# A change to a kernel

A Trainium2 kernel in raw Bass. Each change is traced through the code before it is run; then its result is given, and at the end why.

## The inputs

From the reference program:

~~~python
kernel_name = 'mk_decoder_postln_d2_seqx_r8_7b1a79'
~~~

The reference program's inputs, by name, type and shape:

~~~text
x: float32 [32, 128, 128]
ctx_1024: float32 [32, 77, 128]
fside_Bx16xSxS2_0: float32 [32, 16, 128, 77]
fside_SxS2_0: float32 [128, 77]
mask_BxS2_bf0: bool [32, 77]
L0_attn_wq: float32 [128, 128]
L0_attn_wk: float32 [128, 128]
L0_attn_wv: float32 [128, 128]
L0_attn_wo: float32 [128, 128]
L0_xattn_Wq1: float32 [8, 128, 16]
L0_xattn_Wk1: float32 [8, 128, 16]
L0_xattn_Wv1: float32 [8, 128, 16]
L0_xattn_Wo1: float32 [128, 128]
L0_xattn_Wq2: float32 [8, 128, 16]
L0_xattn_Wk2: float32 [8, 128, 16]
L0_xattn_Wv2: float32 [8, 128, 16]
L0_xattn_Wo2: float32 [128, 128]
L0_xattn_E1: float32 [64, 128]
L0_xattn_D1: float32 [128, 64]
L0_xattn_E2: float32 [64, 128]
L0_xattn_D2: float32 [128, 64]
L0_xattn_g1: float32 [128]
L0_xattn_b1: float32 [128]
L0_xattn_g2: float32 [128]
L0_xattn_b2: float32 [128]
L0_xattn_g3: float32 [128]
L0_xattn_b3: float32 [128]
L0_ffn_router_w: float32 [8, 128]
L0_ffn_router_bias: float32 [8]
L0_ffn_sw1: float32 [128, 256]
L0_ffn_sw3: float32 [128, 256]
L0_ffn_sw2: float32 [256, 128]
L0_ffn_ew1: float32 [8, 128, 128]
L0_ffn_ew2: float32 [8, 128, 128]
L1_attn_ln_w: float32 [128]
L1_attn_ln_b: float32 [128]
L1_attn_W_in: float32 [128, 512]
L1_attn_conv_w: float32 [256, 1, 4]
L1_attn_conv_b: float32 [256]
L1_attn_W_xproj: float32 [256, 40]
L1_attn_W_dt: float32 [8, 256]
L1_attn_b_dt: float32 [256]
L1_attn_A_log: float32 [256, 16]
L1_attn_D_param: float32 [256]
L1_attn_W_out: float32 [256, 128]
L1_xattn_Wq: float32 [128, 128]
L1_xattn_bq: float32 [128]
L1_xattn_Wk: float32 [128, 128]
L1_xattn_bk: float32 [128]
L1_xattn_Wv: float32 [128, 128]
L1_xattn_bv: float32 [128]
L1_xattn_Wo: float32 [128, 128]
L1_xattn_bo: float32 [128]
L1_ffn_gate_W: float32 [8, 128]
L1_ffn_W_gate: float32 [8, 512, 128]
L1_ffn_W_up: float32 [8, 512, 128]
L1_ffn_W_down: float32 [8, 128, 512]
~~~

## The kernel

This version passes the check below. Parts that the changes do not touch are left out, as marked.

~~~python
from contextlib import ExitStack
import concourse.bass as bass
import numpy as np
from concourse import mybir
F32 = mybir.dt.float32
BF16 = mybir.dt.bfloat16
ALU = mybir.AluOpType
ACT = mybir.ActivationFunctionType
AX_X = mybir.AxisListType.X
P = 128
B = 32
D = 128
GB = 4
NG = B // GB
T = GB * P
# ... lines 16 to 22 left out
    def sb(self, name, shape, dt=F32, ctx=None):
        return (ctx or self.ctx).enter_context(self.nc.sbuf_tensor(name, shape, dt))
# ... lines 25 to 41 left out
        ins = nc.vector.bn_stats(ln["st"][:, b, :], src[:, b, :])
    dve.drain()
    for b in range(GB):
        ins = nc.vector.bn_aggr(ln["mv"][:, b, :], ln["st"][:, b, :])
# ... lines 46 to 54 left out
        ins = nc.vector.tensor_scalar(out[:, b, :], src[:, b, :], ln["mv"][:, b, 0:1], ln["rs"][:, b:b + 1],
                                      ALU.subtract, ALU.mult)
# ... lines 57 to 60 left out
        ins = nc.vector.scalar_tensor_tensor(out[:, b, :], src[:, b, :], ln["mv"][:, b, 0:1], ln["rs"][:, b:b + 1].to_broadcast([P, D]),
                                             ALU.subtract, ALU.mult)
    ins.then_inc(done, 1)
LN_SEMS = "st mv lv rs"
def pipeline(eng, slot, shift, n, setup, early, prepare, step, end):
    def body(g, par, left):
        for i in range(shift, n):
            step(g, par, i, left)
            for name, stage in prepare.items():
                if left and slot[name] == i:
                    stage(g + 1, 1 - par)
            for name, stage in early.items():
                if left == 2 and slot[name] == i:
                    stage(g + 2, par)
        for i in range(shift):
            if left:
                step(g + 1, 1 - par, i, left)
            for name, stage in end.items():
                if slot[name] == i:
                    stage(g, par)
    setup()
    for stages, g in ((early, 0), (prepare, 0), (early, 1)):
        for stage in stages.values():
            stage(g, g)
    for i in range(shift):
        step(0, 0, i, 2)
    with eng.Fori(0, NG // 2 - 1) as k:
        body(k * 2, 0, 2)
        body(k * 2 + 1, 1, 2)
    body(NG - 2, 0, 1)
    body(NG - 1, 1, 0)
def attention(c, tag, cross, W, wsem, wcount, xsem=None, loads=None):
    nc, X, PS = c.nc, c.X, c.PS
# ... lines 94 to 99 left out
    s = c.sems(tag, "xs xTp xT kp rot q k bd vp v z s_ready mx ma d e sm rr ex rTp ptp pt o_ready oT yp yr y2 xw cs cTp cT am rc amg " + LN_SEMS)
    ctx = ExitStack()
    sb = lambda n, sh, dt=F32: c.sb(tag + n, sh, dt, ctx)
# ... lines 103 to 120 left out
    if cross:
        bqm = sb("bqm", [D, 4])
        XB = sb("XB", [P, GB, D])
        Cs = sb("Cs", [S2, GB, D])
# ... lines 125 to 129 left out
    AUX, OUT = 7, 6
    def bank(i, rows=P, n=512):
        return PS[0:rows, i, 0:n]
# ... lines 133 to 143 left out
    with nc.Block() as block:
        @block.sync
        def _(sp):
            if loads is not None:
                loads(sp)
            if cross:
                sp.dma_start(Cs[:, :, :], c.dram["ctx"][:, 0:GB, :]).then_inc(s["cs"], 16)
                with sp.Fori(1, NG) as g:
                    sp.wait_ge(s["cTp"], g)
                    sp.dma_start(Cs[:, :, :], c.dram["ctx"][:, bass.ds(g * GB, GB), :]).then_inc(s["cs"], 16)
        @block.gpsimd
        def _(pool):
            def rows(g):
                nc.gpsimd.tensor_copy(Xs[:, :, :], group(c, g)).then_inc(s["xs"], 1)
            def keys(g, par):
                if cross:
                    nc.gpsimd.tensor_tensor(am[:, par], padr[:, bass.ds(g * GB, GB), :], am8[:, :].rearrange("p (o k) -> p o k", o=1).to_broadcast([P, GB, S2]), ALU.add).then_inc(s["amg"], 1)
# ... lines 161 to 165 left out
                for j in range(HG):
                    nc.gpsimd.tensor_tensor(flat(BD[:, par, j]), flat(kT[:, :, :]), W["hmask"][:, j:j + 1].to_broadcast([D, GB * KL]), ALU.mult).then_inc(s["bd"], 1)
# ... lines 168 to 170 left out
            def prelude():
# ... lines 172 to 178 left out
                if cross:
                    nc.gpsimd.tensor_scalar(am8[:, :], W["amask"][:, :], float(np.sqrt(DH)), 0.0, ALU.mult, ALU.add).then_inc(s["am"], 1)
                    nc.gpsimd.tensor_scalar(padr[:, :, :], W["pad"][:, :, :], -BIG, 0.0, ALU.mult, ALU.add).then_inc(s["am"], 1)
                    nc.gpsimd.tensor_tensor(bqm[:, :], W["gmask"][:, :], W["bq"][:, :].to_broadcast([D, 4]), ALU.mult).then_inc(s["am"], 1)
# ... lines 183 to 188 left out
            def body(g, par, left):
# ... lines 190 to 194 left out
                if cross:
                    nc.gpsimd.tensor_tensor(XB[:, :, :], group(c, g), W["bo"][:, :].rearrange("p (o d) -> p o d", o=1).to_broadcast([P, GB, D]), ALU.add).then_inc(s["y2"], 1)
                pool.wait_ge(s["rr"], g + 1)
                nc.gpsimd.tensor_tensor(rx[:, :, :].rearrange("p b (h d) -> p (b h) d", d=DH), rr[:, :].rearrange("p (m o) -> p m o", o=1).to_broadcast([P, GB * H, DH]),
                                        one[:, :].rearrange("p (m o) -> p m o", o=1).to_broadcast([P, GB * H, DH]), ALU.mult).then_inc(s["ex"], 1)
# ... lines 200 to 202 left out
        def _(act):
            def exps(g, u):
                act.wait_ge(s["d"], g * UN + u + 1)
                nc.scalar.activation(E[:, u % 2], DD[:, u % 2], ACT.Exp, scale=SCALE).then_inc(s["e"], 1)
            def x_transposed(g):
                act.wait_ge(s["xTp"], g + 1)
                nc.scalar.copy(xT[:, :], bank(AUX)).then_inc(s["xT"], 1)
            def values(g, par):
                act.wait_ge(s["vp"], g + 1)
                nc.scalar.copy(V[:, par].rearrange("p m (j c) -> p m j c", c=32 + DH)[:, :, :, 0:DH], bank(AUX).rearrange("p (m j d) -> p m j d", j=HG, d=DH)).then_inc(s["v"], 1)
            def context(g):
                act.wait_ge(s["cTp"], g + 1)
                nc.scalar.copy(flat(cT[:, :, :]), bank(AUX, D, GB * S2)).then_inc(s["cT"], 1)
            def keys(g):
                act.wait_ge(s["kp"], g * 2 + 1)
                act.wait_ge(s["bd"], g * HG)
                nc.scalar.activation(flat(kT[:, :, :]), bank(AUX, D, GB * S2), ACT.Identity, bias=W["bk"][:, 0:1]).then_inc(s["k"], 1)
# ... lines 220 to 224 left out
            def first_keys():
                act.wait_ge(s["kp"], 1)
                nc.scalar.activation(flat(kT[:, :, :]), bank(AUX, D, GB * S2), ACT.Identity, bias=W["bk"][:, 0:1]).then_inc(s["k"], 1)
            def slot(g, u, left):
                act.wait_ge(s["ptp"], g * UN + u + 1)
                act.wait_ge(s["o_ready"], g * UN + (u if u else 0))
                nc.scalar.copy(PT[:, u % 2], PS[0:KL, 4:6, :].rearrange("p i (h q) -> p (i h) q", q=P)).then_inc(s["pt"], 1)
# ... lines 232 to 234 left out
            def prelude():
# ... lines 236 to 248 left out
                nc.scalar.copy(PT[:, 0], PS[0:KL, 4:6, :].rearrange("p i (h q) -> p (i h) q", q=P)).then_inc(s["pt"], 1)
                exps(0, 1)
                x_transposed(1)
            def body(g, par, left):
# ... lines 253 to 265 left out
                nc.scalar.copy(rT[:, :], bank(AUX)).then_inc(s["rc"], 1)
# ... lines 267 to 272 left out
        def _(dve):
# ... lines 274 to 298 left out
            def rotate(g, i):
# ... lines 300 to 302 left out
                nc.vector.tensor_tensor(t4(R[:, i, :]), t4(bank(AUX)), f4, ALU.mult).then_inc(s["rot"], 1)
# ... lines 304 to 328 left out
            def body(g, par, left):
# ... lines 330 to 352 left out
                dve.wait_ge(s["yp"], g + 1)
                if cross:
                    dve.wait_ge(s["y2"], g + 1)
                nc.vector.tensor_tensor(flat(Y[:, :, :]), bank(AUX), flat(XB[:, :, :] if cross else group(c, g)), ALU.add).then_inc(s["yr"], 1)
# ... lines 357 to 366 left out
        def _(pe):
# ... lines 368 to 378 left out
            def project(g, i):
                if cross:
                    if i == 0:
                        pe.wait_ge(s["cT"], g + 1)
                        nc.tensor.matmul(bank(AUX, D, GB * S2), W["wk"][:, :], flat(cT[:, :, :]), start=True, stop=True).then_inc(s["kp"], 1)
                    else:
                        pe.wait_ge(s["k"], g + 1)
                        nc.tensor.matmul(bank(AUX), W["wq"][:, :], xT[:, :], start=True, stop=True).then_inc(s["kp"], 1)
                else:
# ... lines 388 to 391 left out
                    nc.tensor.matmul(bank(AUX), W[("wk", "wkp", "wq", "wqp")[i]][:, :], xT[:, :], start=True, stop=True).then_inc(s["kp"], 1)
# ... lines 393 to 446 left out
            def body(g, par, left):
# ... lines 448 to 481 left out
                ins.then_inc(s["yp"], 1)
# ... lines 483 to 490 left out
def linear_attention_block(c, W, wsem, wcount, out):
    nc, X, PS = c.nc, c.X, c.PS
# ... lines 493 to 496 left out
    LANES = 2
    NI = NG // LANES
# ... lines 499 to 503 left out
    class Lane:
        def __init__(self, i):
            sb = lambda n, sh, dt=F32: c.sb(f"x{i}_" + n, sh, dt, ctx)
            self.i = i
            self.s = c.sems(f"x{i}_", "ys cs cTp cT yTp yT q kv vs mx d e sm rc pk pq a bda sTp sT bm tt o y2 n b "
# ... lines 509 to 512 left out
            self.Cs = sb("Cs", [S2, GB, D])
# ... lines 514 to 524 left out
        def bank(self, k, r=P):
            return PS[0:r, 4 * self.i + k, :]
# ... lines 527 to 537 left out
    with nc.Block() as block:
        @block.sync
        def _(sp):
            for L in lanes:
                sp.dma_start(L.Cs[:, :, :], c.dram["ctx"][:, L.i * GB:(L.i + 1) * GB, :]).then_inc(L.s["cs"], 16)
            with sp.Fori(1, NI) as g:
                for L in lanes:
                    sp.wait_ge(L.s["cTp"], g)
                    sp.dma_start(L.Cs[:, :, :], c.dram["ctx"][:, bass.ds((g * LANES + L.i) * GB, GB), :]).then_inc(L.s["cs"], 16)
        @block.gpsimd
        def _(pool):
# ... lines 549 to 554 left out
            def rstd(k):
# ... lines 556 to 558 left out
            def setup():
                for L in lanes:
                    nc.gpsimd.tensor_copy(L.Y[:, :, :], X[:, L.i * GB:(L.i + 1) * GB, :]).then_inc(L.s["ys"], 1)
            def rows(L, g):
                pool.wait_ge(L.s["y2"], g * 4 + 4)
# ... lines 564 to 574 left out
        def _(act):
            def setup():
                act.wait_ge(wsem, wcount)
                act.wait_ge(wp, 2)
                nc.scalar.copy(M[:, :, :], PS[:, 0, 0:2 * D].rearrange("p (i d) -> p i d", i=2)).then_inc(ws, 1)
            def context(L, g):
                act.wait_ge(L.s["cTp"], g + 1)
                nc.scalar.copy(flat(L.cT[:, :, :]), L.bank(2)[:, 0:GB * S2]).then_inc(L.s["cT"], 1)
            def y_transposed(k):
                def stage(L, g):
                    act.wait_ge(L.s["yTp"], g * 3 + k)
                    if k < 3:
                        nc.scalar.copy(L.YT[:, :].rearrange("p (b w a) -> p b w a", b=GB, w=W8), L.bank(3).rearrange("p (b a w) -> p b w a", b=GB, w=W8)).then_inc(L.s["yT"], 1)
                    else:
                        nc.scalar.copy(L.YT[:, :], L.bank(3)).then_inc(L.s["yT"], 1)
                return stage
            def values(k):
                def stage(L, g):
                    act.wait_ge(L.s["kv"], g * 2 + k)
                    nc.scalar.copy(flat(L.V[0:KL[k], :, :]), L.bank(2, KL[k])).then_inc(L.s["vs"], 1)
                return stage
            def exps(k, i):
                def stage(L, g):
                    n = P if i == 0 else KL[k]
                    act.wait_ge(L.s["d"], g * 4 + (2 * k + i - 1))
                    nc.scalar.activation(flat(L.E[0:n, i]), flat(L.DD[0:n, i]), ACT.Exp, scale=DH ** -0.25).then_inc(L.s["e"], 1)
                return stage
            def softmax_transposed(k):
                def stage(L, g):
                    act.wait_ge(L.s["sTp"], g * 2 + k)
                    nc.scalar.copy(L.sT[:, :], L.bank(3)).then_inc(L.s["sT"], 1)
# ... lines 606 to 612 left out
        def _(dve):
# ... lines 614 to 646 left out
            def residual(k, done, bk):
                def stage(L, g):
                    dve.wait_ge(L.s[done], g * (1 if k == 3 else 2) + (1 if k == 3 else k))
                    nc.vector.tensor_tensor(flat(L.Y2[:, :, :]), L.bank(bk), flat(L.Y[:, :, :]), ALU.add).then_inc(L.s["y2"], 1)
                    dve.wait_ge(L.s["y2"], g * 4 + k)
# ... lines 652 to 665 left out
            def outer_sum(L, g):
                dve.wait_ge(L.s["b"], g * 3 + 3)
                nc.vector.tensor_tensor(L.Y2[:, :, :], L.Y[:, :, :], group(c, g * LANES + L.i), ALU.add).then_inc(L.s["y2"], 1)
                dve.wait_ge(L.s["y2"], g * 4 + 4)
# ... lines 670 to 673 left out
            run(dve, lambda: dve.wait_ge(wsem, wcount), attend(1) + attend(2) + [residual(3, "d2", 3), post_norm(3), outer_sum, outer_norm])
        @block.tensor
        def _(pe):
# ... lines 677 to 743 left out
            def setup():
# ... lines 745 to 779 left out
def routed_ffn(c, W, wsem, wcount, out):
    nc, X, PS = c.nc, c.X, c.PS
    NE, SC = 8, 2
    SH = 2
    SLOT = {"stats": 0, "rstd": 0, "norm": 1, "gate": 2, "other": 2, "product": 2, "activate": 3, "route1": 3, "route2": 5, "route3": 6, "route4": 6,
            "shared": 6, "start": 7, "x_T": 5, "x_copy": 7, "rows": 6}
    s = c.sems("f_", "xs xTp xT lg h1 h3 ex sg h t y0 acc0 ep ge ey acc x " + LN_SEMS)
    ctx = ExitStack()
    sb = lambda n, sh, dt=F32: c.sb("f_" + n, sh, dt, ctx)
# ... lines 789 to 794 left out
    sel = sb("sel", [P, GB, NE])
# ... lines 796 to 803 left out
    bank = lambda i, r=P: PS[0:r, i, :]
    bc = lambda ap: ap.rearrange("p (n o) -> p n o", o=1).to_broadcast([P, GB, NE])
    SR = TOP2 + 14
    def first(g, e):
        return isinstance(g, int) and g == 0 and e < 2
    with nc.Block() as block:
        @block.gpsimd
        def _(pool):
# ... lines 812 to 815 left out
            def rstd(g, par):
# ... lines 817 to 819 left out
        def _(act):
            def x_copy(g, par):
                act.wait_ge(s["xTp"], g + 1)
                nc.scalar.copy(xT[:, par, :], bank(0)).then_inc(s["xT"], 1)
            def activate(g, par):
                act.wait_ge(s["lg"], g + 1)
                nc.scalar.activation(el[:, :, :].rearrange("p b e -> p (b e)"), PS[:, 1, 0:GB * NE], ACT.Exp, scale=-1.0).then_inc(s["ex"], 1)
# ... lines 827 to 833 left out
            pipeline(act, SLOT, SH, NE, lambda: act.wait_ge(wsem, wcount), {"x_copy": x_copy}, {"activate": activate}, step, {})
        @block.vector
        def _(dve):
# ... lines 837 to 883 left out
            def norm(g, par):
                ln_apply(dve, nc, group(c, g), Acc[:, par], ln, s, g + 1, s["x"])
            pipeline(dve, SLOT, SH, NE, lambda: dve.wait_ge(wsem, wcount), {},
# ... lines 887 to 889 left out
        def _(pe):
            def transpose(g, par):
                pe.wait_ge(s["xs"], g + 1)
                if not isinstance(g, int) or g > 0:
                    pe.wait_ge(s["h"], g)
                for b in range(GB):
                    ins = nc.tensor.transpose(PS[:, 0, b * P:(b + 1) * P], Xs[:, b, :], c.identf[:, :])
                ins.then_inc(s["xTp"], 1)
# ... lines 898 to 918 left out
            def hidden(g, par, e):
                if not first(g, e):
                    pe.wait_ge(s["ge"], g * NE + e - 1)
                nc.tensor.matmul(bank(6 + e % 2), W["ew1"][:, e, :], xT[:, par, :], start=True, stop=True).then_inc(s["ep"], 1)
            def step(g, par, e, left):
                if isinstance(g, int) and g == 0 and e == 0:
# ... lines 925 to 927 left out
                if not first(g, e):
# ... lines 929 to 934 left out
                elif left:
                    hidden(g + 1, 1 - par, e + 2 - NE)
            pipeline(pe, SLOT, SH, NE, lambda: pe.wait_ge(wsem, wcount), {"x_T": transpose}, {"gate": gate, "other": other, "shared": shared}, step, {})
    c.end_phase(ctx)
PHASES[3] = routed_ffn
def state_space(c, W, wsem, wcount, out):
    nc, X, PS = c.nc, c.X, c.PS
    CH, NS, DC = 2, 16, 4
    NI = NS * CH
# ... lines 944 to 950 stand in the diff
    Xn = sb("Xn", [P, GB, D])
    xnT = sb("xnT", [D, GB, DC - 1 + P])
    Wc = sb("Wc", [D, DC, CH * P])
    U2 = sb("U2", [P, 2, CH, T])
    SZ = sb("SZ", [P, 2, CH, T])
    DT = sb("DT", [P, 2, CH, T])
    DU = sb("DU", [P, 2, CH, T])
    hi = sb("hi", [96, 2, T], BF16)
    E1 = sb("E1", [P, CH, T])
# ... lines 960 to 966 stand in the diff
    dA = sb("dA", [P, ND, GB, P])
    hst = sb("h", [P, ND, T])
    Cs = sb("Cs", [P, ND, T])
    hC = sb("hC", [P, ND, T])
    ln, iln = c.ln, {k: (c.sb("m_i" + k, v.shape, F32, ctx) if k not in ("half", "eps") else v) for k, v in c.ln.items()}
# ... lines 972 to 980 stand in the diff
        @block.sync
        def _(sp):
            sp.dma_start(Wc[:, :, :], c.dram["w4_cwr"]).then_inc(s["cw"], 16)
        @block.gpsimd
        def _(pool):
            def setup():
                nc.gpsimd.memset(nm[:, 2, :], -1.0)
                nc.gpsimd.memset(xnT[:, :, 0:DC - 1], 0.0).then_inc(s["xp0"], 1)
                nc.gpsimd.memset(dA[:, :, :, 0:1], 0.0).then_inc(s["z0"], 1)
# ... lines 990 to 992 left out
                nc.gpsimd.tensor_tensor(Wc[:, :, :], Wc[:, :, :], W["win"][:, 0:CH * P].rearrange("p (o e) -> p o e", o=1).to_broadcast([D, DC, CH * P]), ALU.mult).then_inc(s["wc"], 1)
            def inner_norm(g, par):
                ln_rstd(pool, nc, iln, si, g + 1)
                pool.wait_ge(si["rs"], g + 1)
                if not isinstance(g, int) or g > 0:
# ... lines 998 to 1001 left out
            def inputs(g, par):
                pool.wait_ge(s["dt"], g + 1)
                nc.gpsimd.tensor_tensor(DU[:, par], DT[:, par], U2[:, par], ALU.mult).then_inc(s["du"], 1)
            def step(g, par, i, left):
                n = i // CH
                pool.wait_ge(s["h"], g * NI + i + 1)
                pool.wait_ge(s["Cs"], g * NS + n + 1)
                if not first(g, i, ND):
                    pool.wait_ge(s["yacc"], g * NI + i - ND + 1)
                nc.gpsimd.tensor_tensor(hC[:, i % ND, :], hst[:, i % ND, :], Cs[:, n % ND, :], ALU.mult).then_inc(s["hC"], 1)
            def norm(g, par):
# ... lines 1013 to 1015 left out
        def _(act):
            def setup():
# ... lines 1018 to 1022 left out
                nc.scalar.activation(A[:, :, :], A[:, :, :], ACT.Copy, scale=-1.0).then_inc(s["A"], 1)
                act.wait_ge(s["A"], 2)
            def inner_norm(g, par):
                act.wait_ge(s["nm"], g * 2 + 2)
                for b in range(GB):
                    ins = nc.scalar.activation(Xn[:, b, :], X[:, bass.ds(g * GB + b, 1), :].rearrange("p o d -> p (o d)"), ACT.Identity, scale=iln["rs"][:, b:b + 1], bias=nm[:, 1, b:b + 1])
                ins.then_inc(s["n"], 1)
            def normalised(g, par):
                act.wait_ge(s["xnp"], g + 1)
                nc.scalar.activation(xnT[:, :, DC - 1:DC - 1 + P], bl(bank(0)), ACT.Identity, scale=W["lnw"][:, 0:1], bias=W["lnb"][:, 0:1]).then_inc(s["xnT"], 1)
            def z_copied(g, par):
                for ch in range(CH):
                    act.wait_ge(s["z"], g * CH + ch + 1)
                    nc.scalar.copy(SZ[:, par, ch, :], bank(AUX[ch])).then_inc(s["zc"], 1)
            def silus(g, par):
                for ch in range(CH):
                    act.wait_ge(s["xpc"], g * CH + ch + 1)
                    nc.scalar.activation(U2[:, par, ch, :], bank(AUX[ch]), ACT.Silu, bias=W["cb"][:, ch:ch + 1]).then_inc(s["u"], 1)
                act.wait_ge(s["zc"], g * CH + CH)
# ... lines 1042 to 1051 stand in the diff
                    nc.scalar.activation(DT[:, par, ch, :], bank(AUX[ch]), ACT.Identity, bias=W["bdt"][:, ch:ch + 1]).then_inc(s["ab"], 1)
                act.wait_ge(s["ab"], g * 3 + 2)
                nc.scalar.activation(L[:, :, :], DT[:, par], ACT.Abs).then_inc(s["ab"], 1)
                act.wait_ge(s["ab"], g * 3 + 3)
                nc.scalar.activation(E1[:, :, :], L[:, :, :], ACT.Exp, scale=-1.0).then_inc(s["e"], 1)
            def logs(g, par):
                act.wait_ge(s["w"], g + 1)
                nc.scalar.activation(L[:, :, :], E2[:, :, :], ACT.Ln).then_inc(s["l"], 1)
            def step(g, par, i, left):
# ... lines 1061 to 1075 stand in the diff
                dve.wait_ge(wsem, wcount)
                dve.wait_ge(s["xp0"], 1)
                dve.wait_ge(s["z0"], 1)
            def stats(g, par):
                ln_stats(dve, nc, group(c, g), iln, si, g + 1)
            def rest(g, par):
                dve.wait_ge(s["hi"], g + 1)
                nc.vector.tensor_tensor(R[:, :], bank(0, 96), hi[:, par, :], ALU.subtract).then_inc(s["r"], 1)
            def middle(g, par):
                dve.wait_ge(s["r"], g * 2 + 1)
                nc.vector.tensor_copy(hi[32:64, par, :], R[32:64, :]).then_inc(s["sp"], 1)
                nc.vector.tensor_copy(hi[64:96, par, :], R[64:96, :]).then_inc(s["sp"], 1)
            def last(g, par):
                dve.wait_ge(s["sp"], g * 3 + 2)
                nc.vector.tensor_tensor(R[64:96, :], R[64:96, :], hi[64:96, par, :], ALU.subtract).then_inc(s["r"], 1)
                dve.wait_ge(s["r"], g * 2 + 2)
                nc.vector.tensor_copy(hi[64:96, par, :], R[64:96, :]).then_inc(s["sp"], 1)
            def one_more(g, par):
                dve.wait_ge(s["e"], g + 1)
                nc.vector.tensor_scalar(E2[:, :, :], E1[:, :, :], 1.0, None, ALU.add).then_inc(s["w"], 1)
            def rounding(g, par):
                dve.wait_ge(s["w"], g + 1)
                nc.vector.scalar_tensor_tensor(E1[:, :, :], E2[:, :, :], -1.0, E1[:, :, :], ALU.add, ALU.subtract).then_inc(s["t"], 1)
            def softplus(g, par):
                dve.wait_ge(s["l"], g + 1)
                nc.vector.scalar_tensor_tensor(DT[:, par], DT[:, par], 0.0, L[:, :, :], ALU.max, ALU.add).then_inc(s["m"], 1)
                dve.wait_ge(s["m"], g + 1)
                dve.wait_ge(s["t"], g + 1)
                nc.vector.tensor_tensor(DT[:, par], DT[:, par], E1[:, :, :], ALU.subtract).then_inc(s["dt"], 1)
            def step(g, par, i, left):
                n, ch = i // CH, i % CH
# ... lines 1107 to 1118 stand in the diff
                nc.vector.tensor_tensor_scan(hst[:, i % ND, :], dA[:, i % ND].rearrange("p b l -> p (b l)"), bank(u), 0.0, ALU.mult, ALU.add).then_inc(s["h"], 1)
            def gated(g, par):
                dve.wait_ge(s["yacc"], g * NI + NI)
                for ch in range(CH):
                    nc.vector.scalar_tensor_tensor(YG[:, ch, :], U2[:, par, ch, :], W["dp"][:, ch:ch + 1], bank(5 + ch), ALU.mult, ALU.add).then_inc(s["y1"], 1)
                dve.wait_ge(s["y1"], g * 2 + 2)
                nc.vector.tensor_tensor(YG[:, :, :], YG[:, :, :], SZ[:, par], ALU.mult).then_inc(s["y2"], 1)
            def residual(g, par):
                dve.wait_ge(s["yp"], g + 1)
                nc.vector.scalar_tensor_tensor(flat(Xn[:, :, :]), flat(group(c, g)), 2.0, bank(7), ALU.mult, ALU.add).then_inc(s["r2"], 1)
                dve.wait_ge(s["r2"], g + 1)
                ln_stats(dve, nc, Xn, ln, s, g + 1)
            def norm(g, par):
                ln_apply(dve, nc, group(c, g), Xn, ln, s, g + 1, s["x"])
            pipeline(dve, SLOT, SH, NI, setup, {"inner_stats": stats},
                     {"rest": rest, "middle": middle, "last": last, "one_more": one_more, "rounding": rounding, "softplus": softplus}, step,
                     {"gated": gated, "residual": residual, "norm": norm})
        @block.tensor
        def _(pe):
            def setup():
                pe.wait_ge(wsem, wcount)
                pe.wait_ge(s["wc"], 1)
            def transposed(g, par):
                pe.wait_ge(s["n"], g + 1)
                if not isinstance(g, int) or g > 0:
                    pe.wait_ge(s["ab"], g * 3)
                for b in range(GB):
                    ins = nc.tensor.transpose(PS[:, 0, b * P:(b + 1) * P], Xn[:, b, :], c.identf[:, :])
                ins.then_inc(s["xnp"], 1)
            def project_z(g, par):
                pe.wait_ge(s["xnT"], g + 1)
                for ch in range(CH):
                    nc.tensor.matmul(bank(AUX[ch]), W["win"][:, (CH + ch) * P:(CH + ch + 1) * P], xnT[:, :, DC - 1:DC - 1 + P], start=True, stop=True).then_inc(s["z"], 1)
            def project_x(g, par):
                for ch in range(CH):
                    pe.wait_ge(s["zc"], g * CH + ch + 1)
                    for k in range(DC):
                        ins = nc.tensor.matmul(bank(AUX[ch]), Wc[:, k, ch * P:(ch + 1) * P], xnT[:, :, k:k + P], start=(k == 0), stop=(k == DC - 1))
                    ins.then_inc(s["xpc"], 1)
# ... lines 1158 to 1201 stand in the diff
                nc.tensor.matmul(bank(5 + ch), c.identf[:, :], hC[:, i % ND, :], start=(n == 0), stop=(n == NS - 1)).then_inc(s["yacc"], 1)
            def output(g, par):
                pe.wait_ge(s["y2"], g + 1)
                for b in range(GB):
# ... lines 1206 to 1212 stand in the diff
def context_attention(c, W, wsem, wcount, out):
    attention(c, "k_", True, W, wsem, wcount)
PHASES[5] = context_attention
def sinkhorn_ffn(c, W, wsem, wcount, out):
    nc, X, PS = c.nc, c.X, c.PS
    NE, F, ITERS, SK_EPS = 8, 512, 20, 0.05
    FC = F // P
    K2 = 2 * B
    NT = (2 * B * P + NE * (P - 1)) // P
# ... lines 1222 to 1228 left out
    sb = lambda n, sh, dt=F32: c.sb("e_" + n, sh, dt, ctx)
# ... lines 1230 to 1236 left out
    XL = sb("XL", [P, 2, T])
    LA = sb("LA", [P, B, NE])
    E = sb("E", [P, B, NE])
# ... lines 1240 to 1244 left out
        W[n] = sb("w_" + n, sh, dt)
# ... lines 1246 to 1269 left out
    bank = lambda i, r=P: PS[0:r, i, :]
# ... lines 1271 to 1277 left out
    with nc.Block() as block:
        @block.sync
        def _(sp):
            for k in (0, 1):
                sp.dma_start(XD[P * (RB + k * B):P * (RB + k * B + B), :].rearrange("(b p) d -> p b d", p=P), X[:, :, :]).then_inc(s["xd"], 16)
# ... lines 1283 to 1324 left out
        def _(act):
            act.wait_ge(wsem, wcount)
            for g in range(NG):
# ... lines 1328 to 1330 left out
                nc.scalar.copy(XL[:, g % 2], bank(TRP[g % 2])).then_inc(s["xL"], 1)
# ... lines 1332 to 1345 left out
            def gated(i):
# ... lines 1347 to 1350 left out
            def turned(i):
                act.wait_ge(s["hT"], i + 1)
                if i >= 2:
                    act.wait_ge(s["y"], i - 1)
                nc.scalar.copy(HT[:, i % 2, :], bank(HTB[i % 2])).then_inc(s["hTc"], 1)
# ... lines 1356 to 1361 left out
        def _(dve):
# ... lines 1363 to 1367 left out
            for k in range(ITERS):
# ... lines 1369 to 1383 left out
                nc.vector.tensor_scalar(dg[:, :], c.identf[0:NE, 0:NE], gm[:, 0:1], None, ALU.mult).then_inc(s["dg"], 1)
# ... lines 1385 to 1392 left out
            nc.vector.tensor_scalar(LA[:, :, :], E[:, :, :], float(np.finfo(np.float32).tiny), None, ALU.is_ge).then_inc(s["w"], 1)
# ... lines 1394 to 1476 left out
        def _(pe):
# ... lines 1478 to 1494 left out
            for k in range(ITERS):
# ... lines 1496 to 1498 left out
                nc.tensor.transpose(PS[0:NE, SINK, 0:P], cm[:, :], c.identf[:, :]).then_inc(s["cT"], 1)
# ... lines 1500 to 1507 left out
            nc.tensor.matmul(PS[:, TOTAL, 0:B * NE], W["onesb"][:, :], counts, start=True, stop=True).then_inc(s["rk"], 1)
# ... lines 1509 to 1516 left out
            def x_transposed(i):
# ... lines 1518 to 1520 left out
                nc.tensor.transpose(PS[:, XTB, 0:P], XG[:, i % RB, :], c.identf[:, :]).then_inc(s["xT"], 1)
# ... lines 1522 to 1528 left out
            def h_transposed(i):
# ... lines 1530 to 1532 left out
                for f in range(FC):
                    ins = nc.tensor.transpose(PS[:, HTB[i % 2], f * P:(f + 1) * P], H[:, i % 2, f * P:(f + 1) * P], c.identf[:, :])
# ... lines 1535 to 1553 left out
    c.end_phase(ctx)
PHASES[6] = sinkhorn_ffn
def plan_weights():
    return {
        1: {"wq": [D, D], "wqp": [D, D], "wk": [D, D], "wkp": [D, D], "wv": [D, D], "wo": [D, D],
            "cos": [D, P], "sin": [D, P], "hmask": [D, 4], "cmask": ([P, P], BF16)},
        2: {"wq1": [D, D], "wkv1": [D, 2, D], "wo1": [D, 2, 2, D], "wq2": [D, D], "wkv2": [D, 2, D], "wo2": [D, 2, 2, D],
# ... lines 1561 to 1567 stand in the diff
        6: {"gw": [D, 8], "idx": [P, 8], "ones": [P, P]},
    }
def late_weights():
    return {"onesb": ([P, P], BF16), "tri": ([P, P], BF16), "iota": ([P, P], F32), "row": ([P, 1], F32), "spare": ([P, 71], F32), "again": ([P, 256], F32),
            "wg": ([D, 8, 512], F32), "wu": ([D, 8, 512], F32), "wd": ([P, 32, D], F32)}
def program(nc, dram, out):
    ctx = ExitStack()
    with ctx:
        c = Core(nc, ctx, dram)
        c.X = c.sb("X", [P, B, D])
        c.identf = c.sb("identf", [P, P])
# ... lines 1579 to 1581 left out
        c.PS = ctx.enter_context(nc.psum_tensor("PS", [P, 8, 512], F32))
        rows = P * (2 * B + 4)
# ... lines 1584 to 1586 left out
        for ph, ws in plan.items():
            Ws[ph] = {}
            for n, sh in ws.items():
                sh, dt = sh if isinstance(sh, tuple) else (sh, F32)
# ... lines 1591 to 1600 left out
        def later_loads(sp):
            sp.dma_start(c.X[:, GB:B, :], dram["x"][:, GB:B, :]).then_inc(s_rest, 16)
            for ph in list(plan)[1:]:
                load(sp, ph)
        with nc.Block() as block:
            @block.sync
            def _(sp):
                sp.dma_start(c.X[:, 0:GB, :], dram["x"][:, 0:GB, :]).then_inc(s_x, 16)
                sp.dma_start(c.identf[:, :], dram["identf"]).then_inc(sem[1], 16)
# ... lines 1610 to 1626 left out
def layout(a):
# ... lines 1628 to 1641 left out
    w["w1_sin"] = (np.sin(ang)[:, i].T * np.where(np.arange(D) % 2, 1, -1)[:, None]).astype(f)
    w["w1_hmask"] = (np.arange(D)[:, None] % 32 // 8 == np.arange(4)[None, :]).astype(f)
    w["w5_gmask"] = (np.arange(D)[:, None] // 32 == np.arange(4)[None, :]).astype(f)
    w["w1_cmask"] = np.where(np.arange(P)[None, :] > np.arange(P)[:, None], -BIG, 0.0).astype(bf)
    order = np.array([4 * (i % 2) + i // 2 for i in range(8)])
    head = lambda m: m[order].transpose(1, 0, 2).reshape(D, D)
    for k in (1, 2):
        w[f"w2_wq{k}"] = head(a[f"L0_xattn_Wq{k}"])
        w[f"w2_wkv{k}"] = np.stack([head(a[f"L0_xattn_Wk{k}"]), head(a[f"L0_xattn_Wv{k}"])], 1)
        wo = a[f"L0_xattn_Wo{k}"].T.reshape(4, 2, 16, D)
        z = np.zeros((4, 2, 16, 2, 2, D), f)
# ... lines 1653 to 1657 left out
    w["w2_d1"], w["w2_d2"] = a["L0_xattn_D1"].T, a["L0_xattn_D2"].T
    w["w2_bdm"] = (np.arange(D)[:, None] // 16 == np.arange(D)[None, :] // 16).astype(f)
    tok = np.arange(P) % 16 * 8 + np.arange(P) // 16
    w["w2_qmask"] = np.where(np.arange(D)[None, :] % 16 > tok[:, None], -BIG, 0.0).astype(bf)
    for n in ("g1", "b1", "g2", "b2", "g3", "b3"):
        w["w2_" + n] = np.tile(a["L0_xattn_" + n], (P, 1))
    w["w3_rw"] = a["L0_ffn_router_w"].T
    w["w3_rb"] = np.tile(a["L0_ffn_router_bias"], (P, 1))
    w["w3_idx"] = np.tile(np.arange(8, 0, -1, dtype=f), (P, 1))
    w["w3_sw1"], w["w3_sw3"] = a["L0_ffn_sw1"], a["L0_ffn_sw3"]
    w["w3_sw2"] = a["L0_ffn_sw2"].reshape(2, P, D).transpose(1, 0, 2)
# ... lines 1669 to 1680 stand in the diff
    w["w5_bq"], w["w5_bk"] = a["L1_xattn_bq"][:, None], a["L1_xattn_bk"][:, None]
    w["w5_bv"], w["w5_bo"] = np.tile(a["L1_xattn_bv"], (P, 1)), np.tile(a["L1_xattn_bo"], (P, 1))
    w["w5_hmask"], w["w5_amask"] = w["w1_hmask"], a["fside_SxS2_0"]
    w["w5_pad"] = np.broadcast_to(a["mask_BxS2_bf0"][None], (P, B, S2))
    w["w6_gw"], w["w6_idx"], w["w6_ones"] = a["L1_ffn_gate_W"].T, w["w3_idx"], np.ones((P, P), f)
    w["w6_wg"], w["w6_wu"] = (a["L1_ffn_W_" + n].transpose(2, 0, 1) for n in ("gate", "up"))
    w["w6_wd"] = a["L1_ffn_W_down"].transpose(2, 0, 1).reshape(4, P, 8, D).transpose(1, 2, 0, 3).reshape(P, 32, D)
    w["w6_onesb"], w["w6_tri"] = np.ones((P, P)).astype(bf), (np.arange(P)[:, None] < np.arange(P)[None, :]).astype(bf)
    w["w6_iota"], w["w6_row"] = np.tile(np.arange(P, dtype=f), (P, 1)), np.arange(P, dtype=f)[:, None]
    w["w6_spare"] = w["w6_row"] + P * (np.arange(71, dtype=f) % 4)[None, :]
    w["w6_again"] = np.tile((np.arange(256) % B != 0).astype(f), (P, 1))
    return w
def kernel(**inputs):
    import concourse.bacc as _bacc
    from concourse.bass_utils import run_bass_kernel_spmd as _run
    a = {k: np.asarray(v) for k, v in inputs.items()}
    lay = layout(a)
    need = ["x", "ctx", "identf", "identb"] + [f"w{ph}_{n}" for ph, ws in plan_weights().items() for n in ws] + ["w4_cwr"] + [f"w6_{n}" for n in late_weights()]
    nc = _bacc.Bacc("TRN2", target_bir_lowering=False, num_devices=1)
    arrays, dram = {}, {}
    for name in need:
        v = np.ascontiguousarray(lay[name])
        arrays[f"in_{name}"] = v
        dram[name] = nc.dram_tensor(f"in_{name}", v.shape, mybir.dt.from_np(v.dtype), kind="ExternalInput").ap()
    out = nc.dram_tensor("out_0_dram", (B, P, D), F32, kind="ExternalOutput").ap()
# ... lines 1706 to 1708 left out
~~~

## The check

Each version is built for the chip and then run in the instruction-level simulator with its race detector on. The run must end, and the outputs must be finite and agree with the reference within bounds. A version can fail by a data race, a semaphore race, a deadlock, NaN or inf, wrong values, a read of memory that it has not written, or a refusal by the build. The simulator fills memory that was never written with NaN and refuses most reads of bytes that still belong to an earlier tile.

## Change 1, to the kernel above

~~~diff
--- before.py
+++ after.py
@@ -944,7 +944,7 @@
     ND = 4
     SH = 8
     s = c.sems("m_", "A cw wc xp0 z0 nm n xnp xnT xpc z zc sz u dtp dtr bcp hi r sp dv ab e w l t m dt du "
-                     "B C dA dBu h Cs hC yacc y1 y2 yp r2 x " + LN_SEMS + " ist imv ilv irs")
+                     "B C BTp BT Dg dTp dT dA dB0 dBu h Cs hC yacc y1 y2 yp r2 x " + LN_SEMS + " ist imv ilv irs")
     si = {k: s["i" + k] for k in LN_SEMS.split()}
     ctx = ExitStack()
     sb = lambda n, sh, dt=F32: c.sb("m_" + n, sh, dt, ctx)
@@ -960,7 +960,10 @@
     E2 = sb("E2", [P, CH, T])
     L = sb("L", [P, CH, T])
     YG = sb("YG", [P, CH, T])
-    dtr = sb("dtr", [8, T])
+    dtr = sb("dtr", [104, T])
+    BT = sb("BT", [P, 2, GB, NS])
+    Dg = sb("Dg", [P, ND, GB, P])
+    DuT = sb("DuT", [P, 2, GB, P])
     R = sb("R", [96, T])
     A = sb("A", [P, CH, NS])
     nm = sb("nm", [P, 3, GB])
@@ -972,9 +975,9 @@
     bank = lambda i, r=P: PS[0:r, i, :]
     bl = lambda ap: ap.rearrange("p (b l) -> p b l", b=GB)
     AUX = (7, 0)
-    SLOT = {"gated": 3, "output": 0, "residual": 5, "rstd": 4, "norm": 7, "project_z": 8, "z_copy": 14, "project_x": 10, "silus": 17, "dt_b_c": 15,
-            "parts": 21, "rest": 19, "middle": 20, "last": 20, "dt": 18, "dt_bias": 24, "one_more": 23, "logs": 26,
-            "rounding": 23, "softplus": 25, "inputs": 26, "inner_stats": 11, "inner_rstd": 12, "inner_norm": 18, "xn_T": 23, "xn_copy": 28}
+    SLOT = {"gated": 3, "output": 0, "residual": 5, "rstd": 4, "norm": 7, "project_z": 8, "z_copy": 14, "project_x": 12, "silus": 18, "dt_b_c": 16,
+            "parts": 21, "rest": 19, "middle": 20, "last": 20, "dt": 20, "dt_bias": 24, "one_more": 23, "logs": 26,
+            "rounding": 23, "softplus": 25, "inputs": 26, "inner_stats": 11, "inner_rstd": 12, "inner_norm": 18, "xn_T": 23, "xn_copy": 28, "du_T": 27, "du_copy": 30}
     def first(g, i, depth):
         return isinstance(g, int) and g == 0 and i < depth
     with nc.Block() as block:
@@ -1042,10 +1045,22 @@
                 nc.scalar.activation(SZ[:, par], SZ[:, par], ACT.Silu).then_inc(s["sz"], 1)
                 nc.scalar.preload_act_table_set("natural_log_exp_and_others")
             def parts(g, par):
-                act.wait_ge(s["dtp"], g + 1)
-                nc.scalar.copy(dtr[:, :], bank(7, 8)).then_inc(s["dtr"], 1)
                 act.wait_ge(s["bcp"], g + 1)
+                nc.scalar.copy(dtr[96:104, :], PS[96:104, 0, :]).then_inc(s["dtr"], 1)
                 nc.scalar.copy(hi[:, par, :], bank(0, 96)).then_inc(s["hi"], 1)
+                act.wait_ge(s["BTp"], g + 1)
+                nc.scalar.copy(BT[:, par].rearrange("p b n -> p (b n)"), PS[:, 7, 0:GB * NS]).then_inc(s["BT"], 1)
+            def turned(g, par):
+                act.wait_ge(s["dTp"], g + 1)
+                nc.scalar.copy(DuT[:, par].rearrange("p b d -> p (b d)"), bank(7)).then_inc(s["dT"], 1)
+            def diagonals(g, par, n):
+                if n == 0:
+                    act.wait_ge(s["BT"], g + 1)
+                if not first(g, n, ND):
+                    act.wait_ge(s["dB0"], g * NS + n - ND + 1)
+                for b in range(GB):
+                    ins = nc.scalar.activation(Dg[:, n % ND, b, :], c.identf[:, :], ACT.Copy, scale=BT[:, par, b, n:n + 1])
+                ins.then_inc(s["Dg"], 1)
             def step_sizes(g, par):
                 for ch in range(CH):
                     act.wait_ge(s["dv"], g * CH + ch + 1)
@@ -1061,15 +1076,23 @@
                 n, ch = i // CH, i % CH
                 if i == 0:
                     act.wait_ge(s["dt"], g + 1)
+                if isinstance(g, int) and g == 0 and i == 0:
+                    diagonals(0, 0, 0)
+                    diagonals(0, 0, 1)
                 if not first(g, i, ND):
                     act.wait_ge(s["h"], g * NI + i - ND + 1)
                 nc.scalar.activation(dA[:, i % ND, :, 1:P], bl(DT[:, par, ch, :])[:, :, 1:P], ACT.Exp, scale=A[:, ch, n:n + 1]).then_inc(s["dA"], 1)
+                if ch == 0:
+                    if n + 2 < NS:
+                        diagonals(g, par, n + 2)
+                    elif left:
+                        diagonals(g + 1, 1 - par, n + 2 - NS)
                 if ch == 1:
                     act.wait_ge(s["C"], g * NS + n + 1)
                     if not first(g, n, ND):
                         act.wait_ge(s["hC"], g * NI + CH * (n - ND + 1))
                     nc.scalar.copy(Cs[:, n % ND, :], bank(3)).then_inc(s["Cs"], 1)
-            pipeline(act, SLOT, SH, NI, setup, {"inner_norm": inner_norm, "xn_copy": normalised}, {"z_copy": z_copied, "silus": silus, "parts": parts, "dt_bias": step_sizes, "logs": logs}, step, {})
+            pipeline(act, SLOT, SH, NI, setup, {"inner_norm": inner_norm, "xn_copy": normalised}, {"z_copy": z_copied, "silus": silus, "parts": parts, "dt_bias": step_sizes, "logs": logs, "du_copy": turned}, step, {})
         @block.vector
         def _(dve):
             def setup():
@@ -1107,12 +1130,13 @@
                 if i == 0:
                     dve.wait_ge(s["du"], g + 1)
                 if ch == 0:
+                    dve.wait_ge(s["dB0"], g * NS + n + 1)
+                    u = 2 + n % 2 * 2
+                else:
                     dve.wait_ge(s["B"], g * NS + n + 1)
-                    if not first(g, n, 1):
-                        dve.wait_ge(s["h"], g * NI + i - 1)
-                u = 4 if ch == 0 else 1 + n % 2
-                nc.vector.tensor_tensor(bank(u), bank(1 + n % 2), DU[:, par, ch, :], ALU.mult).then_inc(s["dBu"], 1)
-                dve.wait_ge(s["dBu"], g * NI + i + 1)
+                    u = 1
+                    nc.vector.tensor_tensor(bank(u), bank(u), DU[:, par, ch, :], ALU.mult).then_inc(s["dBu"], 1)
+                    dve.wait_ge(s["dBu"], g * NS + n + 1)
                 dve.wait_ge(s["dA"], g * NI + i + 1)
                 if not first(g, i, ND):
                     dve.wait_ge(s["hC"], g * NI + i - ND + 1)
@@ -1158,44 +1182,64 @@
             def dt_b_c(g, par):
                 pe.wait_ge(s["u"], g * CH + CH)
                 for ch in range(CH):
-                    ins = nc.tensor.matmul(bank(7, 8), W["wxd"][:, ch, :], U2[:, par, ch, :], start=(ch == 0), stop=(ch == CH - 1))
-                ins.then_inc(s["dtp"], 1)
-                for ch in range(CH):
-                    ins = nc.tensor.matmul(bank(0, 96), W["wxb"][:, ch, :], U2[:, par, ch, :], start=(ch == 0), stop=(ch == CH - 1))
+                    ins = nc.tensor.matmul(bank(0, 104), W["wxb"][:, ch, :], U2[:, par, ch, :], start=(ch == 0), stop=(ch == CH - 1))
                 ins.then_inc(s["bcp"], 1)
+                for b in range(GB):
+                    for ch in range(CH):
+                        ins = nc.tensor.matmul(PS[:, 7, b * NS:(b + 1) * NS], U2[:, par, ch, b * P:(b + 1) * P], W["wxb"][:, ch, 0:NS], start=(ch == 0), stop=(ch == CH - 1))
+                ins.then_inc(s["BTp"], 1)
+            def du_transposed(g, par):
+                pe.wait_ge(s["du"], g + 1)
+                for b in range(GB):
+                    ins = nc.tensor.transpose(PS[:, 7, b * P:(b + 1) * P], DU[:, par, 0, b * P:(b + 1) * P], c.identf[:, :])
+                ins.then_inc(s["dTp"], 1)
             def step_sizes(g, par):
                 pe.wait_ge(s["dtr"], g + 1)
                 for ch in range(CH):
                     if ch == 1:
                         pe.wait_ge(s["r"], g * 2 + 1)
-                    nc.tensor.matmul(bank(AUX[ch]), W["wdt"][:, ch * P:(ch + 1) * P], dtr[:, :], start=True, stop=True).then_inc(s["dv"], 1)
+                    if ch == 0:
+                        pe.wait_ge(s["BT"], g + 1)
+                    nc.tensor.matmul(bank(AUX[ch]), W["wdt"][96:104, ch * P:(ch + 1) * P], dtr[96:104, :], start=True, stop=True).then_inc(s["dv"], 1)
             def spread_b(g, par, n):
                 if n == 0:
                     pe.wait_ge(s["sp"], g * 3 + 3)
-                if not first(g, n, 2):
-                    pe.wait_ge(s["h"], g * NI + CH * (n - 1))
-                nc.tensor.matmul(bank(1 + n % 2), W["sel"][:, n:n + 1].to_broadcast([96, P]), hi[:, par, :], start=True, stop=True).then_inc(s["B"], 1)
+                if not first(g, n, 1):
+                    pe.wait_ge(s["h"], g * NI + CH * n)
+                nc.tensor.matmul(bank(1), W["sel"][:, n:n + 1].to_broadcast([96, P]), hi[:, par, :], start=True, stop=True).then_inc(s["B"], 1)
             def spread_c(g, par, n):
                 if n == 0:
                     pe.wait_ge(s["sp"], g * 3 + 3)
                 if not first(g, n, 1):
                     pe.wait_ge(s["Cs"], g * NS + n)
                 nc.tensor.matmul(bank(3), W["sel"][:, NS + n:NS + n + 1].to_broadcast([96, P]), hi[:, par, :], start=True, stop=True).then_inc(s["C"], 1)
+            def first_half_input(g, par, n):
+                if n == 0:
+                    pe.wait_ge(s["dT"], g + 1)
+                pe.wait_ge(s["Dg"], g * NS + n + 1)
+                if not first(g, n, 2):
+                    pe.wait_ge(s["h"], g * NI + CH * (n - 2) + 1)
+                for b in range(GB):
+                    ins = nc.tensor.matmul(PS[:, 2 + n % 2 * 2, b * P:(b + 1) * P], DuT[:, par, b, :], Dg[:, n % ND, b, :], start=True, stop=True)
+                ins.then_inc(s["dB0"], 1)
             def step(g, par, i, left):
                 n, ch = i // CH, i % CH
                 if isinstance(g, int) and g == 0 and i == 0:
+                    first_half_input(0, 0, 0)
+                    first_half_input(0, 0, 1)
                     spread_b(0, 0, 0)
                     spread_c(0, 0, 0)
-                    spread_b(0, 0, 1)
-                if ch == 0:
+                if ch == 1:
                     if n + 1 < NS:
+                        spread_b(g, par, n + 1)
                         spread_c(g, par, n + 1)
                     elif left:
+                        spread_b(g + 1, 1 - par, 0)
                         spread_c(g + 1, 1 - par, 0)
-                elif n + 2 < NS:
-                    spread_b(g, par, n + 2)
-                elif left:
-                    spread_b(g + 1, 1 - par, n + 2 - NS)
+                    if n + 2 < NS:
+                        first_half_input(g, par, n + 2)
+                    elif left:
+                        first_half_input(g + 1, 1 - par, n + 2 - NS)
                 if n == 0 and not (isinstance(g, int) and g == 0):
                     pe.wait_ge(s["y1"], g * 2 - 1 + ch)
                 pe.wait_ge(s["hC"], g * NI + i + 1)
@@ -1206,7 +1250,7 @@
                     for ch in range(CH):
                         ins = nc.tensor.matmul(PS[:, 7, b * D:(b + 1) * D], YG[:, ch, b * P:(b + 1) * P], W["wout"][:, ch, :], start=(ch == 0), stop=(ch == CH - 1))
                 ins.then_inc(s["yp"], 1)
-            pipeline(pe, SLOT, SH, NI, setup, {"xn_T": transposed}, {"project_z": project_z, "project_x": project_x, "dt_b_c": dt_b_c, "dt": step_sizes}, step,
+            pipeline(pe, SLOT, SH, NI, setup, {"xn_T": transposed}, {"project_z": project_z, "project_x": project_x, "dt_b_c": dt_b_c, "dt": step_sizes, "du_T": du_transposed}, step,
                      {"output": output})
     c.end_phase(ctx)
 PHASES[4] = state_space
@@ -1561,7 +1605,7 @@
             "e1": [64, D], "d1": [64, D], "e2": [64, D], "d2": [64, D], "bdm": [D, D], "qmask": ([P, D], BF16),
             "g1": [P, D], "b1": [P, D], "g2": [P, D], "b2": [P, D], "g3": [P, D], "b3": [P, D]},
         3: {"rw": [D, 8], "rb": [P, 8], "idx": [P, 8], "sw1": [D, 256], "sw3": [D, 256], "sw2": [P, 2, D], "ew1": [D, 8, P], "ew2": [P, 8, D]},
-        4: {"lnw": [D, 1], "lnb": [D, 1], "win": [D, 512], "cb": [P, 2], "wxd": [P, 2, 8], "wxb": [P, 2, 96], "wdt": [8, 256],
+        4: {"lnw": [D, 1], "lnb": [D, 1], "win": [D, 512], "cb": [P, 2], "wxb": [P, 2, 104], "wdt": [104, 256],
             "bdt": [P, 2], "alog": [P, 2, 16], "dp": [P, 2], "wout": [P, 2, D], "sel": ([96, 32], BF16)},
         5: {"wq": [D, D], "wk": [D, D], "wv": [D, D], "wo": [D, D], "bq": [D, 1], "bk": [D, 1], "bv": [P, D], "bo": [P, D],
             "hmask": [D, 4], "gmask": [D, 4], "amask": [P, S2], "pad": ([P, B, S2], mybir.dt.uint8)},
@@ -1669,12 +1713,13 @@
     w["w3_ew1"], w["w3_ew2"] = a["L0_ffn_ew1"].transpose(1, 0, 2), a["L0_ffn_ew2"].transpose(1, 0, 2)
     ch = lambda m: m.reshape(2, P, -1).transpose(1, 0, 2)
     w["w4_lnw"], w["w4_lnb"] = a["L1_attn_ln_w"][:, None], a["L1_attn_ln_b"][:, None]
-    w["w4_win"], w["w4_wdt"] = a["L1_attn_W_in"], a["L1_attn_W_dt"]
+    w["w4_win"] = a["L1_attn_W_in"]
+    w["w4_wdt"] = np.concatenate([np.zeros((96, 256), f), a["L1_attn_W_dt"]], 0)
     w["w4_cwr"] = np.tile(a["L1_attn_conv_w"][:, 0, :].T[None], (D, 1, 1))
     w["w4_cb"], w["w4_bdt"], w["w4_dp"] = (ch(a["L1_attn_" + n])[:, :, 0] for n in ("conv_b", "b_dt", "D_param"))
     w["w4_alog"], w["w4_wout"] = ch(a["L1_attn_A_log"]), ch(a["L1_attn_W_out"])
     wx = ch(a["L1_attn_W_xproj"])
-    w["w4_wxd"], w["w4_wxb"] = wx[:, :, 0:8], np.tile(wx[:, :, 8:40], (1, 1, 3))
+    w["w4_wxb"] = np.concatenate([np.tile(wx[:, :, 8:40], (1, 1, 3)), wx[:, :, 0:8]], 2)
     w["w4_sel"] = (np.arange(96)[:, None] % 32 == np.arange(32)[None, :]).astype(bf)
     for n in ("q", "k", "v", "o"):
         w["w5_w" + n] = a["L1_xattn_W" + n].T
~~~

### Trace

1. The hunks in order.
   - Semaphores: adds BTp, BT, Dg, dTp, dT and dB0, and drops none that is still read.
   - Buffers: `dtr` grows to [104, T]; BT, Dg (4 slots) and DuT are new.
   - SLOT: moves project_x to 12, silus to 18, dt_b_c to 16 and dt to 20; adds du_T at 27 and du_copy at 30. "gated" stays 3 and "output" stays 0.
   - ScalarE: `parts` reads banks 0 and 7; `turned` and `diagonals` are new; `step` calls `diagonals`.
   - VectorE `step`: ch 0 takes bank 2 or 4 after dB0; ch 1 multiplies in bank 1 after B.
   - TensorE: dt_b_c writes bank(0, 104) and bank 7; du_transposed writes bank 7; spread_b uses bank 1 only; first_half_input uses banks 2 and 4; `step` changes its issue order.
   - Weights: wxd is merged into wxb, and wdt is padded to 104 rows.

2. Operand legality. `PS[96:104, 0, :]` to `dtr[96:104, :]` starts at partition 96 on both sides. The step-size matmul takes both operands at 96:104 with K = 8. The Trainium skill's TensorE page lists 96 among the row-tile starts. wdt rows 96 to 103 hold W_dt, and wxb columns 96 to 103 hold the dt projection, so the values match. The read of dtr waits on `s["dtr"]`. This closes.

3. Banks 0 and 7 in the preparation. dt_b_c waits `s["u"]` for both channels, so ScalarE has read both AUX banks. The four BT groups in bank 7 run one after another, each finished before the next start flag clears bits. step_sizes waits BT before bank 7 and `r` at 2g+1 before bank 0; `r` follows `hi`, which follows the dtr copy on ScalarE. du_T waits du, which follows softplus and so the reads of bank 7 by dt_bias. This closes.

4. Could PE at trip 29 block on dT for ever? `first_half_input(g + 1, ..., 0)` runs at i = 29 (n = 14) and waits dT for g+1. ScalarE gives dT after its step 30. That step needs h >= 32g+27, and `diagonals(g+1, 1)` needs dB0 >= 16g+14, which is n = 13, issued at PE step 23. ScalarE step 29 needs C for n = 14, issued at PE step 27. dTp comes from du_T after PE step 27. All are available, so no cycle arises here.

5. Preparation stages in a middle trip. VectorE's `rest` after step 19 waits for `hi` from ScalarE after step 21. ScalarE step 21 needs C for n = 10 from PE step 19, where spread_b(10) first waits h >= 20 within the group. VectorE has finished step 19 by then, so h is 20. `one_more` after 23 waits ScalarE's dt_bias after 24; ScalarE step 23 needs C(11) from PE step 21, whose spread_b(11) needs h >= 22. `softplus` after 25 waits logs after 26; ScalarE step 25 needs C(12) from PE step 23, whose spread_b(12) needs h >= 24. These close.

6. Group boundary: how many B increments exist when PE enters step 0 of group g+1? Apart from the start-up call `spread_b(0, 0, 0)` at step 0 of group 0, the new code issues spread_b only under `if ch == 1:`, one n ahead: `spread_b(g, par, n + 1)`, or `spread_b(g + 1, 1 - par, 0)` at n = 15. So after PE step 31 of group g the count is 16(g+1)+1, covering n = 0 of the new group. For g = 0 it is 17. B for n = 1 is issued only at PE step i = 1 of the new group. Before the change, spread_b ran two ahead, so step 31 had already issued n = 1.

7. What does PE do at step 0 of group g+1? ch is 0, so nothing is issued ahead. Then the retained line runs: `if n == 0 and not (isinstance(g, int) and g == 0): pe.wait_ge(s["y1"], g * 2 - 1 + ch)`. In the first Fori trip the call is step(1, 1, 0, 2) with g an expression, so PE waits y1 >= 1. That increment comes from `gated(0)` on VectorE, the first scalar_tensor_tensor over bank 5.

8. When does VectorE run gated(0)? `pipeline` runs `step(g + 1, 1 - par, i, left)` first and then the end stages whose slot equals i, and SLOT gives "gated": 3. So VectorE must finish steps 0, 1, 2 and 3 of group 1 first.
   - Step 0 (n = 0, ch 0): needs dB0 >= 17, issued at PE step 29.
   - Step 1 (n = 0, ch 1): needs B >= 17, issued at PE step 31.
   - Step 2 (n = 1, ch 0): needs dB0 >= 18, issued at PE step 31.
   - Step 3 (n = 1, ch 1): takes the else branch, `dve.wait_ge(s["B"], g * NS + n + 1)`, that is 16 + 1 + 1 = 18.
   B stands at 17.

9. Could another increment supply B = 18? Only spread_b increments B, and the only call for group 1, n = 1 is at PE step i = 1, behind step 0 in PE's own stream. PE step 0 waits y1 >= 1; y1 needs gated(0); gated(0) follows VectorE step 3; VectorE step 3 needs B >= 18; B = 18 needs PE step 1. The cycle is closed. The other engines cannot break it, since neither ScalarE nor GpSimd increments y1 or B. `output` at slot 0 waits y2 from the same gated stage and would block PE at the same place.

10. Does group 0 reach this point? In the prologue PE step 0 has g an int equal to 0, so the y1 wait is skipped. Step 1 issues spread_b(1) after h >= 2, and VectorE reaches h = 2 with B(0) and dB0(0). The group then runs by steps 4 and 5 up to step 31. The hang is met at the first boundary on every schedule.

11. Remaining places. Dg slots are reused after `dB0 >= g*NS + n - ND + 1`, which names the matmul that read the slot. Banks 2 and 4 are reused after h of step 2(n-2), the scan that read them. DuT is rewritten after dTp, which follows the older matmuls on PE, and the skill states that matmuls complete in program order. The output write to bank 7 follows PE's own dT wait. No race is found.

12. Weighing. The buffer, bank and value checks close. The shortened lookahead of spread_b does not fit the wait of PE step 0 on a stage that VectorE runs after its step 3. The forecast is a hang at the boundary from group 0 to group 1 of the state-space phase: PE stuck at y1 >= 1, and VectorE stuck at B >= 18.

Verdict before the run: it deadlocks (chance of passing: 3 in 100).

### Result

The version deadlocked.

~~~text
DeadlockException: Deadlock detected!
simulate(): machine quiescent with 6 timeline(s) still parked — deadlock:
  Core 0: PE waits for DVE, DVE waits for PE.
  The program has branches, so an instruction said to be still to come may never run.
  Core 0: PE is stuck at I-8057 (RegisterAlu, just before kernel.py:1246): m_y1 (Sem152) is 0 and must be >= 1. DVE I-6801 (TensorScalarPtr, kernel.py:1147) would add 1, but comes 4 instructions after I-6793, where DVE is stuck; 7 more instructions would add to it.
  Core 0: DVE is stuck at I-6793 (TensorTensor, kernel.py:1138): m_B (Sem138) is 17 and must be >= 18. PE I-7750 (Matmult, kernel.py:1209) adds 1 on each pass of its loop, and PE is stuck in that loop at I-8057; 58 more instructions would add to it.
  Core 0: SP is stuck at I-8989 (EventSemaphore, just after kernel.py:986): barrier_Pool_Activation_PE_DVE_SP_release (Sem97) is 0 and must be >= 1. PL I-8992 (EventSemaphore, just before kernel.py:33) would add 4, but comes 266 instructions after I-4619, where PL is stuck; 5 more instructions would add to it.
  Core 0: ACT is stuck at I-5621 (RegisterAlu, just before kernel.py:1094): m_C (Sem139) is 17 and must be >= 18. PE I-7756 (Matmult, kernel.py:1215) adds 1 on each pass of its loop, and PE is stuck in that loop at I-8057; 58 more instructions would add to it.
  Core 0: PL is stuck at I-4619 (RegisterAlu, just before kernel.py:1014): m_Cs (Sem149) is 17 and must be >= 18. ACT I-5282 (TensorCopy, kernel.py:1094) adds 1 on each pass of its loop, and ACT is stuck in that loop at I-5621; 59 more instructions would add to it.
~~~

## Trying a fix

Steps 6 to 9 of the trace found this: PE parks at `m_y1` 0 of 1 and DVE at `m_B` 17 of 18, with `gated` behind VectorE step 3. ACT, PL and SP only follow. `gated` must run before the first step that needs B for n = 1.

~~~diff
--- before.py
+++ after.py
@@ -976,5 +976,5 @@
     bl = lambda ap: ap.rearrange("p (b l) -> p b l", b=GB)
     AUX = (7, 0)
-    SLOT = {"gated": 3, "output": 0, "residual": 5, "rstd": 4, "norm": 7, "project_z": 8, "z_copy": 14, "project_x": 12, "silus": 18, "dt_b_c": 16,
+    SLOT = {"gated": 2, "output": 0, "residual": 5, "rstd": 4, "norm": 7, "project_z": 8, "z_copy": 14, "project_x": 12, "silus": 18, "dt_b_c": 16,
             "parts": 21, "rest": 19, "middle": 20, "last": 20, "dt": 20, "dt_bias": 24, "one_more": 23, "logs": 26,
             "rounding": 23, "softplus": 25, "inputs": 26, "inner_stats": 11, "inner_rstd": 12, "inner_norm": 18, "xn_T": 23, "xn_copy": 28, "du_T": 27, "du_copy": 30}
~~~

VectorE steps 0 to 2 of the next group need only B for n = 0 and dB0 for n = 0 and 1, all issued by PE step 31, so `gated` can release y1 and y2. ScalarE reaches dA for step 2 without C for n = 1. No operand or count moves. The remaining risk is a race or wrong value in the new input path, which the hang hid from the second group on. Chance of passing: 86 in 100.

The patched version passed the check.

The run confirms that the hang is gone, and shows no race or wrong value in later groups; the patched version was not run on a chip. The patch cures the fault and gives up one step of delay before `gated`. "`gated` must run before" is too strong: `spread_b` for n = 1, issued before the y1 wait, would also serve. "need only B" leaves out the waits on du, dA and hC.

## Why change 1 failed

An end stage that the producer waits for may follow only those consumer steps whose inputs the producer has already issued. The rule comes from `pipeline`, which runs `step` before the end stages of the same slot, and from each engine's in-order stream. Before the change, the second step of lookahead in `spread_b` protected `gated` at slot 3. The waits are in the program, so a chip would hang too (not run).

The trace in hindsight. The forecast was right, and steps 6 to 9 decided it. Step 9's remark that neither ScalarE nor GpSimd increments y1 or B agrees with the message, which names DVE and PE as the suppliers. Step 10's claim that group 0 runs up to step 31 is borne out by the count that B reached, since PE issues that last increment at that step. The patched version differs in a single slot number and passed, so the checks closed in steps 2 to 5 and 11 hid no other fault that the check catches.

To carry over. When a software-pipelined kernel shortens how far ahead one engine issues work, recount, at each group boundary, what the consumer must finish before the end stage that the producer's next step waits for.
